# A change to a kernel

A Trainium2 kernel in raw Bass. Each change is traced through the code before it is run; then its result is given, and at the end why.

## The inputs

From the reference program:

~~~python
kernel_name = 'mk_xattn_seq_d2_seqx_r8_81db83'
~~~

The reference program's inputs, by name, type and shape:

~~~text
x: float32 [64, 64, 256]
ctx_2048: float32 [64, 64, 256]
mask_1x1xSxS2_fc1: float32 [1, 1, 64, 64]
mask_Bx1xSxS2_ff1: float32 [64, 1, 64, 64]
L0_xattn_ln1_s: float32 [256]
L0_xattn_ln1_b: float32 [256]
L0_xattn_w_qkv: float32 [256, 768]
L0_xattn_b_qkv: float32 [768]
L0_xattn_w_ao: float32 [256, 256]
L0_xattn_b_ao: float32 [256]
L0_xattn_ln2_s: float32 [256]
L0_xattn_ln2_b: float32 [256]
L0_xattn_w_q: float32 [256, 256]
L0_xattn_b_q: float32 [256]
L0_xattn_w_kv: float32 [256, 512]
L0_xattn_b_kv: float32 [512]
L0_xattn_w_co: float32 [256, 256]
L0_xattn_b_co: float32 [256]
L0_xattn_ln3_s: float32 [256]
L0_xattn_ln3_b: float32 [256]
L0_xattn_w1: float32 [256, 1024]
L0_xattn_b1: float32 [1024]
L0_xattn_w2: float32 [1024, 256]
L0_xattn_b2: float32 [256]
L1_xattn_ln1_w: float32 [256]
L1_xattn_ln1_b: float32 [256]
L1_xattn_ln2_w: float32 [256]
L1_xattn_ln2_b: float32 [256]
L1_xattn_maa_x: float32 [256]
L1_xattn_maa_w1: float32 [256, 160]
L1_xattn_maa_w2: float32 [5, 32, 256]
L1_xattn_maa_stack: float32 [1, 5, 256]
L1_xattn_time_decay: float32 [256]
L1_xattn_td_w1: float32 [256, 64]
L1_xattn_td_w2: float32 [64, 256]
L1_xattn_u: float32 [32, 8, 1]
L1_xattn_Wr: float32 [256, 256]
L1_xattn_Wk: float32 [256, 256]
L1_xattn_Wv: float32 [256, 256]
L1_xattn_Wg: float32 [256, 256]
L1_xattn_Wo: float32 [256, 256]
L1_xattn_gn_w: float32 [256]
L1_xattn_gn_b: float32 [256]
L1_xattn_ffn_maa_k: float32 [256]
L1_xattn_ffn_maa_r: float32 [256]
L1_xattn_Wfk: float32 [256, 256]
L1_xattn_Wfr: float32 [256, 256]
L1_xattn_Wfv: float32 [256, 256]
~~~

## The kernel

This version passes the check below. Parts that the changes do not touch are left out, as marked.

~~~python
import concourse.bass as bass
from concourse import mybir
from contextlib import ExitStack
import numpy as np
FP32 = mybir.dt.float32
ALU = mybir.AluOpType
ACT = mybir.ActivationFunctionType
AX = mybir.AxisListType
B, S, C = 64, 64, 256
P = 128
HALVES = C // P
TILES = B * S // P
BPT = P // S
NH, HD = 16, 16
PAIRS = NH // 2
GROUPS = P // 32
PW = 2 * HD + 2
# ... lines 18 to 20 left out
RH, RS = 32, 8
HPH = RH // HALVES
DM, DD, NMIX = 32, 64, 5
# ... lines 24 to 32 left out
def ds(t, n):
    return bass.ds(t * n, n)
def later(n):
    return not isinstance(n, int) or n > 0
class Core:
    pass
def semaphores(nc, ctx, *names):
    return [ctx.enter_context(nc.semaphore(n)) for n in names]
def col(core, name, i):
    return core.cols[:, COLS[name][0] + i:COLS[name][0] + i + 1]
def load_phase(core, dram):
    nc = core.nc
    with ExitStack() as ctx:
        loaded, prepared = semaphores(nc, ctx, "loaded", "prepared")
        block = ctx.enter_context(nc.Block())
        loads = [(core.x[:, :], dram["x"]), (core.cols[:, :], dram["cols"]), (core.ident[:, :], dram["ident"]),
                 (core.parity[:, :], dram["parity"]),
                 (core.self_mask[:, :], dram["self_mask"]), (core.cross_mask[:, :], dram["cross_mask"])]
        for name in FIRST_WEIGHTS:
            loads.append((core.weights[name][:, :], dram[name]))
        for n in range(3):
            loads.append((core.rows[:, n, :], dram["rows"][n:n + 1, :].partition_broadcast(P)))
        split = len(loads) // 2
        @block.sync
        def _(sp):
            for dst, src in loads[:split]:
                sp.dma_start(dst, src).then_inc(loaded, 16)
# ... lines 60 to 71 stand in the diff
                act.dma_start(dst, src).then_inc(loaded, 16)
        @block.vector
        def _(dve):
            dve.wait_ge(loaded, 16 * len(loads))
            for n, (q, k) in enumerate((("b_q_self", "b_k_self"), ("b_q_cross", "b_k_cross"))):
                a = COLS[q][0]
                nc.vector.tensor_scalar_mul(core.q_bias[:, n, :], core.cols[:, a:a + 2], HD ** -0.5)
                for half in range(HALVES):
                    nc.vector.tensor_scalar(core.k_bias[:, n, half, :], core.parity[:, :], col(core, k, half),
                                            None, ALU.mult)
            for bias, mask in ((core.self_bias, core.self_mask), (core.cross_bias, core.cross_mask)):
                nc.vector.tensor_scalar(bias[:, :], mask[:, :], -1.0, MASKED, ALU.add, ALU.mult)
    with ExitStack() as ctx:
        [stats_of] = semaphores(nc, ctx, "first_stats")
        block = ctx.enter_context(nc.Block())
        @block.vector
        def _(dve):
            with dve.Fori(0, TILES) as t:
                nc.vector.bn_stats(core.stats[:, ds(t, 6)], core.x[:, ds(t, C)])
def load_second_phase(core, dram):
    nc = core.nc
    with ExitStack() as ctx:
        [loaded] = semaphores(nc, ctx, "second_loaded")
# ... lines 95 to 101 left out
        def _(sp):
            for dst, src in loads[0::2]:
                sp.dma_start(dst, src).then_inc(loaded, 16)
            sp.wait_ge(loaded, 16 * len(loads))
        @block.scalar
        def _(act):
            for dst, src in loads[1::2]:
                act.dma_start(dst, src).then_inc(loaded, 16)
def norm_phase(core, name):
    nc = core.nc
    with ExitStack() as ctx:
        step, var_ready, std_ready = semaphores(nc, ctx, f"{name}_step", f"{name}_var_ready", f"{name}_std_ready")
# ... lines 114 to 118 left out
        def _(dve):
            nc.vector.tensor_tensor(a, m2_even, m2_odd, ALU.add)
            nc.vector.tensor_tensor(b, mean_even, mean_odd, ALU.subtract)
            nc.vector.tensor_tensor(core.neg_mean[:, :], mean_even, mean_odd, ALU.add).then_inc(step, 1)
            dve.wait_ge(step, 1)
            nc.vector.tensor_tensor(b, b, b, ALU.mult).then_inc(step, 1)
            dve.wait_ge(step, 2)
            nc.vector.tensor_scalar(b, b, 0.25, None, ALU.mult).then_inc(step, 1)
            dve.wait_ge(step, 3)
            nc.vector.scalar_tensor_tensor(out=c, in0=a, scalar=1.0 / C, in1=b, op0=ALU.mult,
                                           op1=ALU.add).then_inc(var_ready, 1)
            dve.wait_ge(std_ready, 1)
            nc.vector.reciprocal(core.rstd[:, :], a).then_inc(step, 1)
            dve.wait_ge(step, 4)
            nc.vector.scalar_tensor_tensor(out=core.neg_mean[:, :], in0=core.neg_mean[:, :], scalar=-0.5,
                                           in1=core.rstd[:, :], op0=ALU.mult, op1=ALU.mult)
        @block.scalar
        def _(act):
            act.wait_ge(var_ready, 1)
            nc.scalar.activation(a, c, ACT.Sqrt, bias=core.eps[:, :]).then_inc(std_ready, 1)
def attention_phase(core, cross):
    nc = core.nc
    kind = "cross" if cross else "self"
    n = int(cross)
    ln_s, ln_b = ("ln2_s", "ln2_b") if cross else ("ln1_s", "ln1_b")
    wq, q0 = (core.w["w_q"], 0) if cross else (core.w["w_qkv"], 0)
    wk, k0 = (core.w["w_kv"], 0) if cross else (core.w["w_qkv"], C)
    wv, v0 = (core.w["w_kv"], C) if cross else (core.w["w_qkv"], 2 * C)
    wo = core.w["w_co"] if cross else core.w["w_ao"]
    with ExitStack() as ctx:
# ... lines 149 to 186 stand in the diff
                    load(t)
        @block.gpsimd
        def _(pool):
            with pool.Fori(0, TILES) as t:
                pool.wait_ge(xn_ready, t + 1)
                xt = core.x[:, ds(t, C)]
# ... lines 193 to 230 stand in the diff
                        for b in range(BPT):
                            last = nc.tensor.matmul(
                                scores[b * S:(b + 1) * S, g, half * P:(half + 1) * P],
# ... lines 234 to 276 stand in the diff
            def normalise(t):
                if later(t):
# ... lines 279 to 291 stand in the diff
                    for e in range(2):
                        last = nc.scalar.activation(
                            kT[:, half, e, :], qk[:, (HALVES + half) * P:(HALVES + half + 1) * P], ACT.Identity,
                            scale=core.parity[:, e:e + 1], bias=core.k_bias[:, n, half, e:e + 1])
                last.then_inc(q_copied, 1)
            def copy_values(t):
                act.wait_ge(v_ready, t + 1)
# ... lines 299 to 404 stand in the diff
    n4 = 4
    runs, hidden = TILES // n4, F1 // P
    w1, w2 = core.w["w1"], core.w["w2"]
    with ExitStack() as ctx:
        def sb(name, shape):
            return ctx.enter_context(nc.sbuf_tensor(f"gelu_{name}", shape, FP32))
        xn = sb("xn", [P, n4, C])
        lnT = sb("lnT", [P, HALVES, n4 * P])
        hT = sb("hT", [P, hidden, n4 * P])
        tr = core.banks[0:2]
        up_banks = core.banks[2:5]
        down_banks = core.banks[5:7]
        names = ("xn_ready", "xnT_ready", "ln_ready", "up_ready", "gelu_ready", "down_ready", "x_ready", "bias_added")
        (xn_ready, xnT_ready, ln_ready, up_ready, gelu_ready, down_ready, x_ready,
         bias_added) = semaphores(nc, ctx, *(f"gelu_{s}" for s in names))
        block = ctx.enter_context(nc.Block())
        @block.gpsimd
        def _(pool):
            with pool.Fori(0, runs) as s:
                pool.wait_ge(xn_ready, s + 1)
                xs = core.x[:, ds(s, n4 * C)].rearrange("p (j c) -> p j c", j=n4)
                nc.gpsimd.tensor_tensor(xs, xs, core.rows[:, 2, :].unsqueeze(1).to_broadcast([P, n4, C]),
                                        ALU.add).then_inc(bias_added, 1)
        @block.tensor
        def _(pe):
            def transpose(s):
                pe.wait_ge(xn_ready, s + 1)
                if later(s):
                    pe.wait_ge(ln_ready, s)
                for half in range(HALVES):
                    for j in range(n4):
                        last = nc.tensor.transpose(tr[half][:, j * P:(j + 1) * P],
                                                   xn[:, j, half * P:(half + 1) * P], core.ident[:, :])
                last.then_inc(xnT_ready, 1)
            def up(s):
                pe.wait_ge(ln_ready, s + 1)
# ... lines 441 to 447 left out
            def down(s):
                pe.wait_ge(gelu_ready, s * hidden + hidden)
                if later(s):
                    pe.wait_ge(x_ready, s * n4)
# ... lines 452 to 469 left out
        def _(act):
            def copy_in(s):
                act.wait_ge(xnT_ready, s + 1)
                for half in range(HALVES):
                    last = nc.scalar.activation(lnT[:, half, :], tr[half], ACT.Identity,
                                                scale=col(core, "ln3_s", half), bias=col(core, "ln3_b", half))
                last.then_inc(ln_ready, 1)
            def gelus(s):
                if later(s):
                    act.wait_ge(down_ready, 2 * s)
                for h in range(hidden):
                    act.wait_ge(up_ready, s * hidden + h + 1)
                    nc.scalar.activation(hT[:, h, :], up_banks[h % len(up_banks)], ACT.Gelu_apprx_tanh,
                                         bias=col(core, "b1", h)).then_inc(gelu_ready, 1)
# ... lines 484 to 491 left out
        def _(dve):
            def normalise(s):
                if later(s):
                    dve.wait_ge(xnT_ready, s)
                for j in range(n4):
                    t = s * n4 + j
                    last = nc.vector.tensor_scalar(xn[:, j, :], core.x[:, ds(t, C)], core.rstd[:, ds(t, 1)],
                                                   core.neg_mean[:, ds(t, 1)], ALU.mult, ALU.add)
                last.then_inc(xn_ready, 1)
            def add_residual(s):
                for j in range(n4):
                    t = s * n4 + j
                    if j % 2 == 0:
                        dve.wait_ge(down_ready, 2 * s + j // 2 + 1)
                    if j == 0:
                        dve.wait_ge(bias_added, s + 1)
                    xt = core.x[:, ds(t, C)]
                    nc.vector.tensor_tensor(xt, down_banks[j // 2][:, (j % 2) * C:(j % 2 + 1) * C], xt,
                                            ALU.add).then_inc(x_ready, 1)
                for j in range(n4):
                    t = s * n4 + j
                    dve.wait_ge(x_ready, t + 1)
                    nc.vector.bn_stats(core.stats[:, ds(t, 6)], core.x[:, ds(t, C)])
# ... lines 515 to 529 left out
def recurrence_phase(core):
    nc = core.nc
    w = core.w
    with ExitStack() as ctx:
        def sb(name, shape):
            return ctx.enter_context(nc.sbuf_tensor(f"rec_{name}", shape, FP32))
# ... lines 536 to 556 left out
        tr, small = core.banks[0], core.banks[1]
# ... lines 558 to 563 left out
        sem = dict(zip(names, semaphores(nc, ctx, *(f"rec_{n}" for n in names))))
# ... lines 565 to 578 left out
        def _(pool):
            with pool.Fori(0, RUNS) as s:
                for m in range(NMIX):
                    pool.wait_ge(mixed_ready, s * NMIX + m + 1)
                    if m >= 2:
                        pool.wait_ge(proj_ready, s * NMIX + m - 1)
                    nc.gpsimd.tensor_tensor(
                        xm[:, m % 2, :, :].rearrange("p h (b t) -> p (h b) t", t=S),
                        mixed[:, m % 2, :, :].rearrange("p h (b t) -> p (h b) t", t=S),
                        xa[:, :, :, 1:S + 1].rearrange("p h b t -> p (h b) t"), ALU.add).then_inc(xm_ready, 1)
        @block.tensor
        def _(pe):
            def transpose(s):
                pe.wait_ge(xn_ready, s + 1)
                if later(s):
                    pe.wait_ge(bonus_sum_copied, s)
                for half in range(HALVES):
                    for c in range(CH):
                        a = half * RT + c * P
                        last = nc.tensor.transpose(tr[:, a:a + P], xn[:, c, half * P:(half + 1) * P], core.ident[:, :])
                last.then_inc(xnT_ready, 1)
# ... lines 600 to 610 left out
            def mix(s, m):
# ... lines 612 to 616 left out
                rows = slice(f * DM, (f + 1) * DM) if f < 4 else slice(0, DM)
# ... lines 618 to 622 left out
            def project(s, m):
                pe.wait_ge(xm_ready, s * NMIX + m + 1)
                if m == NW:
# ... lines 626 to 629 left out
                    last.then_inc(proj_ready, 1)
# ... lines 631 to 643 left out
                last.then_inc(proj_ready, 1)
# ... lines 645 to 672 left out
            def sum_heads(s, n):
# ... lines 674 to 677 left out
                for c in range(CH):
                    for jj in range(JG):
                        a = c * C + (half * RS + j0 + jj) * HPH
                        rows = st[:, n, jj, :, :].rearrange("p b t -> p (b t)")[:, c * P:(c + 1) * P]
# ... lines 682 to 688 left out
            def body(s, u, more, _):
                pieces = front(s + 1, 1 - u) if more else [lambda: None] * 9
                for n in range(GROUPS_R):
                    spread(s, u, n)
                    if n:
                        sum_heads(s, n - 1)
                    pieces[n]()
                sum_heads(s, GROUPS_R - 1)
                pieces[8]()
# ... lines 698 to 701 left out
        def _(act):
            def copy_in(s):
                act.wait_ge(xnT_ready, s + 1)
                if later(s):
                    act.wait_ge(xm_ready, s * NMIX)
                for half in range(HALVES):
                    last = nc.scalar.activation(xa[:, half, :, 1:S + 1],
                                                tr[:, half * RT:(half + 1) * RT].rearrange("p (b t) -> p b t", t=S),
                                                ACT.Identity, scale=col(core, "r_ln1_w", half),
                                                bias=col(core, "r_ln1_b", half))
                last.then_inc(xa_ready, 1)
# ... lines 713 to 716 left out
            def copy(s, u, m):
                act.wait_ge(proj_ready, s * NMIX + m + 1)
                bank = proj_banks[m % 2]
                if m == NW:
                    nc.scalar.activation(decay_in[:, :], tr[0:DD, 0:RT], ACT.Tanh).then_inc(decay_tanh, 1)
# ... lines 722 to 729 left out
            def decay(s, u):
                act.wait_ge(decay_ready, s + 1)
                for half in range(HALVES):
                    last = nc.scalar.activation(decay_exp[:, half * RB:(half + 1) * RB, :].rearrange("p b t -> p (b t)"),
                                                proj_banks[NV % 2][:, half * RT:(half + 1) * RT], ACT.Exp,
                                                bias=col(core, "time_decay", half))
# ... lines 736 to 756 left out
            def body(s, u, more, _):
                if more:
                    front(s + 1, 1 - u)
                square(s)
                if more:
                    tokens(s + 1)
# ... lines 763 to 766 left out
        def _(dve):
            def normalise(s):
                if later(s):
                    dve.wait_ge(xnT_ready, s)
                for c in range(CH):
                    t = s * CH + c
                    last = nc.vector.tensor_scalar(xn[:, c, :], core.x[:, ds(t, C)], core.rstd[:, ds(t, 1)],
                                                   core.neg_mean[:, ds(t, 1)], ALU.mult, ALU.add)
                last.then_inc(xn_ready, 1)
# ... lines 776 to 841 left out
            def finish(s):
                dve.wait_ge(v_tok_copied, s + 1)
                dve.wait_ge(bonus_sum_copied, s + 1)
                heads = o[:, :].rearrange("p (h j) -> p h j", j=RS)
                nc.vector.tensor_tensor(heads, v_tok[:, :].rearrange("p (h j) -> p h j", j=RS),
                                        bonus_sum[:, :].unsqueeze(2).to_broadcast([P, CH * RH, RS]),
                                        ALU.mult).then_inc(o_bonus, 1)
# ... lines 849 to 851 left out
                nc.vector.tensor_tensor(by_half, o_bank.rearrange("p (q j h) -> p q h j", q=CH * HALVES, j=RS), by_half,
                                        ALU.add).then_inc(o_ready, 1)
                dve.wait_ge(o_ready, s + 1)
                nc.vector.tensor_reduce(out=mean[:, :], in_=heads, op=ALU.add, axis=AX.X).then_inc(mean_ready, 1)
                dve.wait_ge(mean_ready, s + 1)
                nc.vector.tensor_scalar(mean[:, :], mean[:, :], 1.0 / RS, None, ALU.mult).then_inc(mean_scaled, 1)
# ... lines 858 to 861 left out
            def sum_squares(s):
                dve.wait_ge(sq_ready, s + 1)
                nc.vector.tensor_reduce(out=core.var[:, ds(s, CH * RH)], in_=o_sq[:, :].rearrange("p (h j) -> p h j", j=RS),
                                        op=ALU.add, axis=AX.X).then_inc(var_stored, 1)
            def body(s, u, more, norm):
                for n in range(GROUPS_R):
                    recur(s, u, n)
                    if more and n == 0:
                        shift(s + 1)
                    if more and n >= 2 and n < 7:
                        mix(s + 1, n - 2)
                    if n == 1 and later(s):
                        sum_squares(s - 1)
                    if norm and n == 7:
                        normalise(s + 2)
                if more:
                    make_bonus(s + 1, 1 - u)
                finish(s)
                if more:
                    gate(s + 1)
# ... lines 882 to 891 left out
def gate_phase(core):
    nc = core.nc
    with ExitStack() as ctx:
        def sb(name, shape):
            return ctx.enter_context(nc.sbuf_tensor(f"gate_{name}", shape, FP32))
# ... lines 897 to 900 left out
        tr, proj = core.banks[0], core.banks[1]
        (std_ready, rstd_ready, on_ready, onT_ready, onT_copied, y_ready, proj_ready, x_ready) = semaphores(
# ... lines 903 to 906 left out
        def _(pe):
            def transpose(s):
                pe.wait_ge(on_ready, s + 1)
                if later(s):
                    pe.wait_ge(onT_copied, s)
                for half in range(HALVES):
                    for c in range(CH):
                        a = half * RT + c * P
                        last = nc.tensor.transpose(tr[:, a:a + P], on[:, c * C + half * P:c * C + (half + 1) * P],
                                                   core.ident[:, :])
                last.then_inc(onT_ready, 1)
            def project(s):
                pe.wait_ge(y_ready, s + 1)
                if later(s):
                    pe.wait_ge(x_ready, s)
# ... lines 922 to 926 left out
                last.then_inc(proj_ready, 1)
# ... lines 928 to 935 left out
        def _(act):
            nc.scalar.activation(rstd[:, :], core.var[:, :], ACT.Sqrt, scale=1.0 / RS,
                                 bias=core.eps[:, :]).then_inc(std_ready, 1)
# ... lines 939 to 950 left out
        def _(dve):
            def scale(s):
                if later(s):
                    dve.wait_ge(onT_ready, s)
                nc.vector.tensor_tensor(on[:, :].rearrange("p (h j) -> p h j", j=RS),
                                        core.o[:, ds(s, CH * C)].rearrange("p (h j) -> p h j", j=RS),
                                        rstd[:, ds(s, CH * RH)].unsqueeze(2).to_broadcast([P, CH * RH, RS]),
                                        ALU.mult).then_inc(on_ready, 1)
            def gate(s):
                dve.wait_ge(onT_copied, s + 1)
                if later(s):
                    dve.wait_ge(proj_ready, s)
                nc.vector.scalar_tensor_tensor(out=yT[:, :], in0=onT[:, :], scalar=0.5,
                                               in1=core.gate[:, ds(s, HALVES * RT)], op0=ALU.mult,
                                               op1=ALU.mult).then_inc(y_ready, 1)
            def add_residual(s):
                dve.wait_ge(proj_ready, s + 1)
                xs = core.x[:, ds(s, CH * C)]
                nc.vector.tensor_tensor(xs, proj, xs, ALU.add).then_inc(x_ready, 1)
                dve.wait_ge(x_ready, s + 1)
                for c in range(CH):
                    t = s * CH + c
                    nc.vector.bn_stats(core.stats[:, ds(t, 6)], core.x[:, ds(t, C)])
            dve.wait_ge(std_ready, 1)
            nc.vector.reciprocal(rstd[:, :], rstd[:, :]).then_inc(rstd_ready, 1)
# ... lines 976 to 988 left out
def channel_phase(core, out):
    nc = core.nc
    w = core.w
    with ExitStack() as ctx:
        def sb(name, shape):
            return ctx.enter_context(nc.sbuf_tensor(f"ch_{name}", shape, FP32))
# ... lines 995 to 1001 left out
        tr, key, recept, value = (core.banks[i] for i in range(4))
        names = ("xn_ready xnT_ready xc_ready first_slot sx_ready mixed_ready key_ready relu_ready kk_ready recept_ready "
                 "rr_ready value_ready rv_ready out_ready stored").split()
        (xn_ready, xnT_ready, xc_ready, first_slot, sx_ready, mixed_ready, key_ready, relu_ready, kk_ready, recept_ready,
         rr_ready, value_ready, rv_ready, out_ready, stored) = semaphores(nc, ctx, *(f"ch_{n}" for n in names))
        block = ctx.enter_context(nc.Block())
        @block.sync
        def _(sp):
            with sp.Fori(0, RUNS) as s:
                sp.wait_ge(out_ready, s + 1)
                sp.dma_start(out[:, ds(s, CH * C)], core.x[:, ds(s, CH * C)]).then_inc(stored, 16)
            sp.wait_ge(stored, 16 * RUNS)
        @block.gpsimd
        def _(pool):
            def square(s):
# ... lines 1017 to 1019 left out
                nc.gpsimd.tensor_tensor(kk[:, :], relu[:, :], relu[:, :], ALU.mult).then_inc(kk_ready, 1)
# ... lines 1021 to 1024 left out
        def _(pe):
            def front(s):
                pe.wait_ge(xn_ready, s + 1)
# ... lines 1028 to 1033 left out
                last.then_inc(xnT_ready, 1)
# ... lines 1035 to 1073 left out
        def _(act):
            def copy_in(s):
                act.wait_ge(xnT_ready, s + 1)
                if later(s):
                    act.wait_ge(mixed_ready, s)
                for half in range(HALVES):
                    last = nc.scalar.activation(xc[:, half, :, 1:S + 1],
                                                tr[:, half * RT:(half + 1) * RT].rearrange("p (b t) -> p b t", t=S),
                                                ACT.Identity, scale=col(core, "r_ln2_w", half),
                                                bias=col(core, "r_ln2_b", half))
                last.then_inc(xc_ready, 1)
            def nonlinear(s):
# ... lines 1086 to 1090 left out
                if later(s):
                    act.wait_ge(out_ready, s)
# ... lines 1093 to 1101 left out
        def _(dve):
            def normalise(s):
                if later(s):
                    dve.wait_ge(xnT_ready, s)
                for c in range(CH):
                    t = s * CH + c
                    last = nc.vector.tensor_scalar(xn[:, c, :], core.x[:, ds(t, C)], core.rstd[:, ds(t, 1)],
                                                   core.neg_mean[:, ds(t, 1)], ALU.mult, ALU.add)
                last.then_inc(xn_ready, 1)
            def shift(s):
                nc.vector.tensor_copy(xc[:, :, :, 0], core.state_rows[:, 0, :, ds(s, RB)]).then_inc(first_slot, 1)
# ... lines 1113 to 1127 left out
            def finish(s):
                dve.wait_ge(value_ready, s + 1)
                dve.wait_ge(rr_ready, s + 1)
                nc.vector.tensor_tensor(rr[:, :], value, rr[:, :], ALU.mult).then_inc(rv_ready, 1)
                dve.wait_ge(rv_ready, s + 1)
                xs = core.x[:, ds(s, CH * C)]
                nc.vector.tensor_tensor(xs, rr[:, :], xs, ALU.add).then_inc(out_ready, 1)
# ... lines 1135 to 1151 left out
def build(nc, dram, out):
    core = Core()
    core.nc, core.dram = nc, dram
    with ExitStack() as ctx:
        def sb(name, shape, scope=ctx):
            return scope.enter_context(nc.sbuf_tensor(name, shape, FP32))
        def weights(table, scope):
            for k, (kb, n) in table.items():
                core.weights[k] = sb(k, [P, kb * n], scope)
                core.w[k] = core.weights[k][:, :].rearrange("p (k n) -> p k n", k=kb)
        core.weights, core.w = {}, {}
        core.x = sb("x", [P, TILES * C])
        core.cols = sb("cols", [P, NCOLS])
        core.ident = sb("ident", [P, P])
        core.stats = sb("stats", [P, TILES * 6])
        core.norm_tmp = sb("norm_tmp", [P, 3, TILES])
        core.neg_mean = sb("neg_mean", [P, TILES])
        core.rstd = sb("rstd", [P, TILES])
        core.eps = sb("eps", [P, 1])
        core.psum = ctx.enter_context(nc.psum_tensor("psum", [P, 8 * 512], FP32))
        core.banks = [core.psum[:, i * 512:(i + 1) * 512] for i in range(8)]
        with ExitStack() as first:
            core.rows = sb("rows", [P, 3, C], first)
            core.parity = sb("parity", [P, 2], first)
            core.q_bias = sb("q_bias", [P, 2, HALVES], first)
            core.k_bias = sb("k_bias", [P, 2, HALVES, 2], first)
            core.self_mask = sb("self_mask", [P, S], first)
# ... lines 1179 to 1185 stand in the diff
            attention_phase(core, False)
            norm_phase(core, "norm2")
            attention_phase(core, True)
            norm_phase(core, "norm3")
            gelu_phase(core)
        core.head_sum = sb("head_sum", [P, HPH])
        core.spread = sb("spread", [P, RS, P])
        core.maa_w2a, core.maa_w2b = sb("maa_w2a", [P, C]), sb("maa_w2b", [DM, C])
        core.td_w2 = sb("td_w2", [DD, C])
        core.state_rows = sb("state_rows", [P, 2, HALVES, B])
        core.state0 = sb("state0", [P, HALVES * RS, B])
        core.o = sb("o", [P, TILES * C])
        core.gate = sb("gate", [P, TILES * C])
        core.var = sb("var", [P, TILES * RH])
        weights(SECOND_WEIGHTS, ctx)
        load_second_phase(core, dram)
        norm_phase(core, "norm4")
        recurrence_phase(core)
        gate_phase(core)
        norm_phase(core, "norm5")
        channel_phase(core, out)
def lay_out(inputs):
# ... lines 1208 to 1211 left out
    def rows(w):
# ... lines 1213 to 1222 left out
    ctx = a["ctx_2048"]
# ... lines 1224 to 1249 left out
def kernel(**inputs):
# ... lines 1251 to 1254 left out
    dram = {k: nc.dram_tensor(f"in_{k}", v.shape, mybir.dt.from_np(v.dtype), kind="ExternalInput").ap()
# ... lines 1256 to 1260 left out
~~~

## The check

Each version is built for the chip and then run in the instruction-level simulator with its race detector on. The run must end, and the outputs must be finite and agree with the reference within bounds. A version can fail by a data race, a semaphore race, a deadlock, NaN or inf, wrong values, a read of memory that it has not written, or a refusal by the build. The simulator fills memory that was never written with NaN and refuses most reads of bytes that still belong to an earlier tile. The race detector takes semaphore waits and drains, with what follows from them, as order. Queue order serves between TensorE's matmuls and transposes, except in the row-tile case below; on another engine it does not order a compute instruction's write after an earlier compute instruction's read, whatever the distance. It also counts as data races, when nothing orders them, two engines on one PSUM bank and 32-partition quadrant, reads included; two matmuls from different row tiles of one tiling mode into one bank and quadrant; and two Pool instructions in which different Q7 cores both read or both write the same 16 partitions, the cores being counted from each operand's start partition. A wait on an engine's compute instruction covers its earlier compute instructions. Most reads of SBUF or PSUM bytes last written under another tensor's name are refused, padding included.

## Change 1, to the kernel above

~~~diff
--- before.py
+++ after.py
@@ -60,12 +60,14 @@
             sp.wait_ge(loaded, 16 * len(loads))
         @block.gpsimd
         def _(pool):
-            nc.gpsimd.memset(core.vpad[:, :, :, :], 0.0).then_inc(prepared, 1)
+            nc.gpsimd.memset(core.vpad[:, :, :], 0.0).then_inc(prepared, 1)
             nc.gpsimd.memset(core.eps[:, :], EPS).then_inc(prepared, 1)
             pool.wait_ge(prepared, 2)
-            nc.gpsimd.memset(core.vpad[0:S, :, :, 2 * HD:2 * HD + 1], 1.0).then_inc(prepared, 1)
-            nc.gpsimd.memset(core.vpad[S:P, :, :, 2 * HD + 1:PW], 1.0).then_inc(prepared, 1)
-            pool.wait_ge(prepared, 4)
+            for e in range(2):
+                for b in range(BPT):
+                    a = b * PW + 2 * HD + e
+                    nc.gpsimd.memset(core.vpad[e * S:(e + 1) * S, :, a:a + 1], 1.0).then_inc(prepared, 1)
+            pool.wait_ge(prepared, 6)
         @block.scalar
         def _(act):
             for dst, src in loads[split:]:
@@ -149,38 +151,36 @@
         def sb(name, shape):
             return ctx.enter_context(nc.sbuf_tensor(f"{kind}_{name}", shape, FP32))
         xn = sb("xn", [P, C])
-        lnT = sb("lnT", [P, HALVES, 3 * S])
+        lnT = sb("lnT", [P, HALVES, P])
         qT = sb("qT", [P, HALVES, P])
         kT = sb("kT", [P, HALVES, 2, P])
-        z = sb("z", [P, PAIRS, P])
+        z = sb("z", [P, NH, S])
+        probs = sb("probs", [P, NH * S])
         zT = sb("zT", [P, PAIRS, P])
         row_max = sb("row_max", [P, NH])
         recip = sb("recip", [P, NH])
         heads = sb("heads", [P, C])
         headsT = sb("headsT", [P, HALVES, P])
-        if cross:
-            encT = sb("encT", [P, HALVES, 3 * S])
+        encT = sb("encT", [P, HALVES, P]) if cross else None
         kvT = encT if cross else lnT
-        tr, qk, vv, oo = (core.banks[i] for i in (0, 1, 2, 7))
+        tr, qk, vv, proj = (core.banks[i] for i in (0, 1, 2, 7))
         scores = core.psum[:, 3 * 512:7 * 512].rearrange("p (g n) -> p g n", n=512)
+        outs = core.psum[:, 3 * 512:5 * 512].rearrange("p (r n) -> p r n", n=P)
         pT = core.psum[:, 5 * 512:7 * 512]
-        (xn_ready, xnT_ready, ln_ready, qk_ready, v_ready, q_copied, v_copied, scores_ready,
-         masked, biased, max_ready, shifted, probs_ready, probsT_ready, probsT_copied, out_ready,
-         recip_ready, heads_ready, headsT_ready, headsT_copied, proj_ready, x_ready, bias_added,
-         ln_repeated, enc_loaded) = semaphores(
-            nc, ctx, *(f"{kind}_{s}" for s in (
-                "xn_ready", "xnT_ready", "ln_ready", "qk_ready", "v_ready", "q_copied", "v_copied",
-                "scores_ready", "masked", "biased", "max_ready", "shifted", "probs_ready",
-                "probsT_ready", "probsT_copied", "out_ready", "recip_ready", "heads_ready",
-                "headsT_ready", "headsT_copied", "proj_ready", "x_ready", "bias_added",
-                "ln_repeated", "enc_loaded")))
+        names = ("xn_ready xnT_ready ln_ready qk_ready v_ready q_copied v_copied scores_ready masked biased max_ready "
+                 "shifted probs_ready probsT_ready probsT_copied out_ready recip_ready heads_ready headsT_ready "
+                 "headsT_copied proj_ready x_ready bias_added enc_loaded").split()
+        (xn_ready, xnT_ready, ln_ready, qk_ready, v_ready, q_copied, v_copied, scores_ready, masked, biased, max_ready,
+         shifted, probs_ready, probsT_ready, probsT_copied, out_ready, recip_ready, heads_ready, headsT_ready,
+         headsT_copied, proj_ready, x_ready, bias_added, enc_loaded) = semaphores(nc, ctx, *(f"{kind}_{s}" for s in names))
         block = ctx.enter_context(nc.Block())
+        def there(t):
+            return not isinstance(t, int) or t < TILES
         if cross:
             @block.sync
             def _(sp):
                 def load(t):
-                    sp.dma_start(encT[:, :, 0:P], core.dram["enc"][:, :, ds(t, P)]).then_inc(enc_loaded, 16)
-                    sp.dma_start(encT[:, :, P:3 * S], core.dram["enc"][:, :, bass.ds(t * P, S)]).then_inc(enc_loaded, 16)
+                    sp.dma_start(encT[:, :, :], core.dram["enc"][:, :, ds(t, P)]).then_inc(enc_loaded, 16)
                 load(0)
                 with sp.Fori(1, TILES) as t:
                     sp.wait_ge(v_ready, t)
@@ -193,38 +193,38 @@
                 nc.gpsimd.tensor_tensor(xt, xt, core.rows[:, n, :], ALU.add).then_inc(bias_added, 1)
         @block.tensor
         def _(pe):
-            def project_in(t):
+            def transpose_in(t):
                 pe.wait_ge(xn_ready, t + 1)
-                if later(t - 1):
-                    pe.wait_ge(headsT_copied, t - 1)
+                if later(t - 2):
+                    pe.wait_ge(headsT_copied, t - 2)
                 for half in range(HALVES):
                     last = nc.tensor.transpose(tr[:, half * P:(half + 1) * P], xn[:, half * P:(half + 1) * P],
                                                core.ident[:, :])
                 last.then_inc(xnT_ready, 1)
+            def project_qk(t):
                 pe.wait_ge(ln_ready, t + 1)
                 if cross:
-                    pe.wait_ge(enc_loaded, 32 * t + 32)
+                    pe.wait_ge(enc_loaded, 16 * t + 16)
                 for dst, w, c0, src in ((0, wq, q0, lnT), (HALVES, wk, k0, kvT)):
                     for half in range(HALVES):
                         for kb in range(HALVES):
                             last = nc.tensor.matmul(
                                 qk[:, (dst + half) * P:(dst + half + 1) * P],
-                                w[:, kb, c0 + half * P:c0 + (half + 1) * P], src[:, kb, 0:P],
+                                w[:, kb, c0 + half * P:c0 + (half + 1) * P], src[:, kb, :],
                                 start=(kb == 0), stop=(kb == HALVES - 1))
                 last.then_inc(qk_ready, 1)
+            def project_v(t):
                 if later(t):
                     pe.wait_ge(v_copied, t)
-                if not cross:
-                    pe.wait_ge(ln_repeated, t + 1)
-                for j in range(2):
-                    for kb in range(HALVES):
-                        last = nc.tensor.matmul(vv[:, j * C:(j + 1) * C], kvT[:, kb, j * S:j * S + P],
-                                                wv[:, kb, v0:v0 + C], start=(kb == 0), stop=(kb == HALVES - 1))
+                for kb in range(HALVES):
+                    last = nc.tensor.matmul(vv[:, 0:C], kvT[:, kb, :], wv[:, kb, v0:v0 + C],
+                                            start=(kb == 0), stop=(kb == HALVES - 1))
                 last.then_inc(v_ready, 1)
             def score(t):
                 pe.wait_ge(q_copied, t + 1)
-                if later(t):
-                    pe.wait_ge(probsT_copied, t)
+                if later(t - 1):
+                    pe.wait_ge(heads_ready, t - 1)
+                    pe.wait_ge(probsT_copied, t - 1)
                 for half in range(HALVES):
                     for g in range(GROUPS):
                         rows = slice(32 * g, 32 * (g + 1))
@@ -234,43 +234,61 @@
                                 qT[rows, half, b * S:(b + 1) * S],
                                 kT[rows, half, :, b * S:(b + 1) * S], start=True, stop=True)
                 last.then_inc(scores_ready, 1)
+            def transpose_probs(t):
+                pe.wait_ge(probs_ready, t + 1)
+                if there(t + 1):
+                    pe.wait_ge(masked, t + 2)
+                for pair in range(PAIRS):
+                    last = nc.tensor.transpose(pT[:, pair * P:(pair + 1) * P], probs[:, pair * P:(pair + 1) * P],
+                                               core.ident[:, :])
+                last.then_inc(probsT_ready, 1)
             def attend(t):
-                pe.wait_ge(probs_ready, t + 1)
-                for pair in range(PAIRS):
-                    last = nc.tensor.transpose(pT[:, pair * P:(pair + 1) * P], z[:, pair, :], core.ident[:, :])
-                last.then_inc(probsT_ready, 1)
                 pe.wait_ge(probsT_copied, t + 1)
                 pe.wait_ge(v_copied, t + 1)
-                if later(t):
-                    pe.wait_ge(x_ready, t)
                 for pair in range(PAIRS):
-                    for b in range(BPT):
-                        last = nc.tensor.matmul(oo[b * S:(b + 1) * S, pair * PW:(pair + 1) * PW],
-                                                zT[:, pair, b * S:(b + 1) * S], core.vpad[:, b, pair, :],
-                                                start=True, stop=True)
+                    last = nc.tensor.matmul(outs[:, pair, 0:BPT * PW], zT[:, pair, :], core.vpad[:, pair, :],
+                                            start=True, stop=True)
                 last.then_inc(out_ready, 1)
-            def project_out(t):
+            def transpose_heads(t):
                 pe.wait_ge(heads_ready, t + 1)
                 for half in range(HALVES):
                     last = nc.tensor.transpose(tr[:, half * P:(half + 1) * P], heads[:, half * P:(half + 1) * P],
                                                core.ident[:, :])
                 last.then_inc(headsT_ready, 1)
+            def project_out(t):
                 pe.wait_ge(headsT_copied, t + 1)
+                if later(t):
+                    pe.wait_ge(x_ready, t)
                 for kb in range(HALVES):
-                    last = nc.tensor.matmul(oo[:, 0:C], headsT[:, kb, :], wo[:, kb, :],
+                    last = nc.tensor.matmul(proj[:, 0:C], headsT[:, kb, :], wo[:, kb, :],
                                             start=(kb == 0), stop=(kb == HALVES - 1))
                 last.then_inc(proj_ready, 1)
-            project_in(0)
+            def body(t):
+                if there(t + 1):
+                    score(t + 1)
+                if there(t + 2):
+                    transpose_in(t + 2)
+                if later(t):
+                    project_out(t - 1)
+                transpose_probs(t)
+                if there(t + 2):
+                    project_qk(t + 2)
+                attend(t)
+                if there(t + 2):
+                    project_v(t + 2)
+                transpose_heads(t)
+            transpose_in(0)
+            project_qk(0)
+            project_v(0)
             score(0)
-            def body(t):
-                project_in(t + 1)
-                attend(t)
-                score(t + 1)
-                project_out(t)
+            transpose_in(1)
+            project_qk(1)
+            project_v(1)
             body(0)
-            with pe.Fori(1, TILES - 1) as t:
+            with pe.Fori(1, TILES - 2) as t:
                 body(t)
-            attend(TILES - 1)
+            body(TILES - 2)
+            body(TILES - 1)
             project_out(TILES - 1)
         @block.scalar
         def _(act):
@@ -279,13 +297,18 @@
                     act.wait_ge(xnT_ready, t)
                 nc.scalar.activation(xn[:, :], core.x[:, ds(t, C)], ACT.Identity, scale=core.rstd[:, ds(t, 1)],
                                      bias=core.neg_mean[:, ds(t, 1)]).then_inc(xn_ready, 1)
-            def copy_in(t):
+            def copy_ln(t):
                 act.wait_ge(xnT_ready, t + 1)
-                for half in range(HALVES):
-                    last = nc.scalar.activation(lnT[:, half, 0:P], tr[:, half * P:(half + 1) * P], ACT.Identity,
+                if later(t):
+                    act.wait_ge(v_ready, t)
+                for half in range(HALVES):
+                    last = nc.scalar.activation(lnT[:, half, :], tr[:, half * P:(half + 1) * P], ACT.Identity,
                                                 scale=col(core, ln_s, half), bias=col(core, ln_b, half))
                 last.then_inc(ln_ready, 1)
+            def copy_qk(t):
                 act.wait_ge(qk_ready, t + 1)
+                if later(t):
+                    act.wait_ge(scores_ready, t)
                 for half in range(HALVES):
                     nc.scalar.activation(qT[:, half, :], qk[:, half * P:(half + 1) * P], ACT.Identity,
                                          scale=HD ** -0.5, bias=core.q_bias[:, n, half:half + 1])
@@ -299,106 +322,123 @@
                 if later(t):
                     act.wait_ge(out_ready, t)
                 for e in range(2):
-                    rows = slice(e * S, (e + 1) * S)
                     for b in range(BPT):
-                        j = (b + e) % 2
+                        a = b * PW + e * HD
                         last = nc.scalar.activation(
-                            core.vpad[rows, b, :, e * HD:(e + 1) * HD],
-                            vv[rows, j * C:(j + 1) * C].rearrange("p (r e d) -> p r e d", r=PAIRS, e=2)[:, :, e, :],
+                            core.vpad[e * S:(e + 1) * S, :, a:a + HD],
+                            vv[b * S:(b + 1) * S, 0:C].rearrange("p (r e d) -> p r e d", r=PAIRS, e=2)[:, :, e, :],
                             ACT.Copy)
                 last.then_inc(v_copied, 1)
             def exps(t):
                 act.wait_ge(shifted, t + 1)
-                nc.scalar.activation(z[:, :, :], z[:, :, :], ACT.Exp).then_inc(probs_ready, 1)
+                if later(t):
+                    act.wait_ge(probsT_ready, t)
+                nc.scalar.activation(probs[:, :], z[:, :, :].rearrange("p h k -> p (h k)"),
+                                     ACT.Exp).then_inc(probs_ready, 1)
             def copy_probs(t):
                 act.wait_ge(probsT_ready, t + 1)
+                if later(t):
+                    act.wait_ge(out_ready, t)
                 for j in range(2):
                     last = nc.scalar.activation(zT[:, j * PAIRS // 2:(j + 1) * PAIRS // 2, :],
                                                 pT[:, j * 512:(j + 1) * 512], ACT.Copy)
                 last.then_inc(probsT_copied, 1)
             def copy_heads(t):
                 act.wait_ge(headsT_ready, t + 1)
+                if later(t):
+                    act.wait_ge(proj_ready, t)
                 for half in range(HALVES):
                     last = nc.scalar.activation(headsT[:, half, :], tr[:, half * P:(half + 1) * P], ACT.Identity,
                                                 bias=col(core, f"b_v_{kind}", half))
                 last.then_inc(headsT_copied, 1)
-            def body(t, more):
-                copy_in(t + 1)
+            def body(t):
+                if there(t + 2):
+                    copy_ln(t + 2)
                 copy_probs(t)
-                if more:
-                    normalise(t + 2)
-                copy_values(t + 1)
+                if there(t + 2):
+                    copy_qk(t + 2)
+                if there(t + 3):
+                    normalise(t + 3)
+                if there(t + 1):
+                    exps(t + 1)
+                    copy_values(t + 1)
                 copy_heads(t)
-                exps(t + 1)
             normalise(0)
-            copy_in(0)
+            copy_ln(0)
+            copy_qk(0)
             copy_values(0)
             normalise(1)
+            copy_ln(1)
+            copy_qk(1)
+            normalise(2)
             exps(0)
-            body(0, True)
-            with act.Fori(1, TILES - 2) as t:
-                body(t, True)
-            body(TILES - 2, False)
-            copy_probs(TILES - 1)
-            copy_heads(TILES - 1)
+            body(0)
+            with act.Fori(1, TILES - 3) as t:
+                body(t)
+            for t in range(TILES - 3, TILES):
+                body(t)
         @block.vector
         def _(dve):
-            def softmax_shift(t):
-                mask, bias = ((m[:, ds(t, S)] for m in (core.cross_mask, core.cross_bias)) if cross
-                              else (core.self_mask[:, :], core.self_bias[:, :]))
+            def apply_mask(t):
+                mask = core.cross_mask[:, ds(t, S)] if cross else core.self_mask[:, :]
                 dve.wait_ge(scores_ready, t + 1)
+                if later(t):
+                    dve.wait_ge(probs_ready, t)
                 for half in range(HALVES):
                     last = nc.vector.tensor_tensor(
-                        z[:, half * GROUPS:(half + 1) * GROUPS, :].rearrange("p g (e k) -> p g e k", e=2),
+                        z[:, half * PAIRS:(half + 1) * PAIRS, :].rearrange("p (g e) k -> p g e k", e=2),
                         scores[:, :, half * P:(half + 1) * P].rearrange("p g (e k) -> p g e k", e=2),
                         mask.unsqueeze(1).unsqueeze(1).to_broadcast([P, GROUPS, 2, S]), ALU.mult)
                 last.then_inc(masked, 1)
+            def subtract_max(t):
+                bias = core.cross_bias[:, ds(t, S)] if cross else core.self_bias[:, :]
                 dve.wait_ge(masked, t + 1)
-                by_head = z[:, :, :].rearrange("p r (e k) -> p (r e) k", e=2)
-                nc.vector.tensor_tensor(by_head, by_head, bias.unsqueeze(1).to_broadcast([P, NH, S]),
+                nc.vector.tensor_tensor(z[:, :, :], z[:, :, :], bias.unsqueeze(1).to_broadcast([P, NH, S]),
                                         ALU.add).then_inc(biased, 1)
                 dve.wait_ge(biased, t + 1)
-                nc.vector.tensor_reduce(out=row_max[:, :], in_=by_head, op=ALU.max, axis=AX.X).then_inc(max_ready, 1)
+                nc.vector.tensor_reduce(out=row_max[:, :], in_=z[:, :, :], op=ALU.max, axis=AX.X).then_inc(max_ready, 1)
                 dve.wait_ge(max_ready, t + 1)
-                nc.vector.tensor_tensor(by_head, by_head, row_max[:, :].unsqueeze(2).to_broadcast([P, NH, S]),
+                nc.vector.tensor_tensor(z[:, :, :], z[:, :, :], row_max[:, :].unsqueeze(2).to_broadcast([P, NH, S]),
                                         ALU.subtract).then_inc(shifted, 1)
-            def repeat(t):
-                if not cross:
-                    dve.wait_ge(ln_ready, t + 1)
-                    if later(t):
-                        dve.wait_ge(v_ready, t)
-                    nc.vector.tensor_copy(lnT[:, :, P:3 * S], lnT[:, :, 0:S]).then_inc(ln_repeated, 1)
             def divide(t):
                 dve.wait_ge(out_ready, t + 1)
-                pairs = oo[:, 0:PAIRS * PW].rearrange("p (r n) -> p r n", n=PW)
-                nc.vector.reciprocal(recip[:, :].rearrange("p (r e) -> p r e", e=2),
-                                     pairs[:, :, 2 * HD:PW]).then_inc(recip_ready, 1)
+                for b in range(BPT):
+                    rows = slice(b * S, (b + 1) * S)
+                    last = nc.vector.reciprocal(recip[rows, :].rearrange("p (r e) -> p r e", e=2),
+                                                outs[rows, :, b * PW + 2 * HD:(b + 1) * PW])
+                last.then_inc(recip_ready, 1)
                 dve.wait_ge(recip_ready, t + 1)
                 if later(t):
                     dve.wait_ge(headsT_ready, t)
-                nc.vector.tensor_tensor(
-                    heads[:, :].rearrange("p (r e d) -> p r e d", e=2, d=HD),
-                    pairs[:, :, 0:2 * HD].rearrange("p r (e d) -> p r e d", e=2),
-                    recip[:, :].rearrange("p (r e) -> p r e", e=2).unsqueeze(3).to_broadcast([P, PAIRS, 2, HD]),
-                    ALU.mult).then_inc(heads_ready, 1)
+                for b in range(BPT):
+                    rows = slice(b * S, (b + 1) * S)
+                    last = nc.vector.tensor_tensor(
+                        heads[rows, :].rearrange("p (r e d) -> p r e d", e=2, d=HD),
+                        outs[rows, :, b * PW:b * PW + 2 * HD].rearrange("p r (e d) -> p r e d", e=2),
+                        recip[rows, :].rearrange("p (r e) -> p r e", e=2).unsqueeze(3).to_broadcast([S, PAIRS, 2, HD]),
+                        ALU.mult)
+                last.then_inc(heads_ready, 1)
             def add_residual(t):
                 xt = core.x[:, ds(t, C)]
                 dve.wait_ge(proj_ready, t + 1)
                 dve.wait_ge(bias_added, t + 1)
-                nc.vector.tensor_tensor(xt, oo[:, 0:C], xt, ALU.add).then_inc(x_ready, 1)
+                nc.vector.tensor_tensor(xt, proj[:, 0:C], xt, ALU.add).then_inc(x_ready, 1)
                 dve.wait_ge(x_ready, t + 1)
                 nc.vector.bn_stats(core.stats[:, ds(t, 6)], xt)
-            repeat(0)
-            softmax_shift(0)
             def body(t):
-                repeat(t + 1)
+                if there(t + 1):
+                    apply_mask(t + 1)
+                if later(t):
+                    add_residual(t - 1)
+                if there(t + 1):
+                    subtract_max(t + 1)
                 divide(t)
-                softmax_shift(t + 1)
-                add_residual(t)
+            apply_mask(0)
+            subtract_max(0)
             body(0)
             with dve.Fori(1, TILES - 1) as t:
                 body(t)
-            divide(TILES - 1)
+            body(TILES - 1)
             add_residual(TILES - 1)
 def gelu_phase(core):
     nc = core.nc
@@ -1179,7 +1219,7 @@
             core.self_bias = sb("self_bias", [P, S], first)
             core.cross_mask = sb("cross_mask", [P, TILES * S], first)
             core.cross_bias = sb("cross_bias", [P, TILES * S], first)
-            core.vpad = sb("vpad", [P, BPT, PAIRS, PW], first)
+            core.vpad = sb("vpad", [P, PAIRS, BPT * PW], first)
             weights(FIRST_WEIGHTS, first)
             load_phase(core, dram)
             norm_phase(core, "norm1")
~~~

### Trace

1. The hunks, in order.
- Load phase: `core.vpad` is set as three dims; four memsets of one column replace two; the `prepared` target goes from 4 to 6.
- Attention buffers: `lnT` and `encT` shrink to P columns, `z` becomes [P, NH, S], `probs` is new, `oo` (bank 7) becomes `proj`, `outs` is a view of banks 3 and 4; `ln_repeated` goes; one encoder DMA per tile.
- TensorE: the helpers are split, and the loop runs two tiles ahead for inputs and one ahead for scores.
- ScalarE: the copies are split, `exps` writes `probs`, and new waits appear.
- VectorE: `apply_mask` and `subtract_max` are split, `repeat` goes, and `divide` works per half of the partitions.
- `vpad` becomes [P, PAIRS, BPT * PW].

2. `vpad`. Old bytes per partition are 2·8·34·4 = 2176; new are 8·68·4 = 2176. The ones go to columns `a = b * PW + 2 * HD + e`, which are 32, 33, 66 and 67, on partitions `e * S`. Increments: zero fill 1, eps 1, four column memsets, total 6, equal to the wait. The zero fill is ordered before the ones by `pool.wait_ge(prepared, 2)`. The four memsets touch different bytes.

3. Space. `probs` adds 4096 bytes; `lnT` loses 512 and `encT` loses 512. Growth in the cross pass is 3072 bytes. The weight tables are left out, so no total can be formed.

4. Is the attend product right? `zT[:, pair, :]` has partitions (e, key) and columns (b, token). `vpad[:, pair, :]` holds 68 columns, 34 for each b. Output rows of b use columns from b * 34, and `divide` reads exactly `outs[rows, :, b * PW ...]`. The row sums come from the ones at b * 34 + 32 + e. Eight pairs at 128 columns each fill two banks, and 68 columns never cross one. The values agree. `copy_values` reads `vv[b * S...]` and writes partitions `e * S`: 64 partitions starting at 0 or 64 on both sides. The Trainium skill's SBUF page takes an operand's partitions from its own dim 0, so each side has its own start.

5. Shape of `z`. Head = half·8 + 2g + e; `z[:, half * PAIRS:(half + 1) * PAIRS, :]` takes 8 heads and splits as (g e). `probs[:, pair * P...]` is then heads 2·pair and 2·pair + 1, as `zT` expects.

6. Score banks in a middle trip. In `body(t)`, `score(t + 1)` writes banks 3 to 6. Earlier contents: scores of tile t (read by `apply_mask(t)`), `outs` of t−1 (read by `divide(t - 1)`), `pT` of t−1 (read by `copy_probs(t - 1)`). `heads_ready >= t` covers the second and `probsT_copied >= t` the third. For the first, `transpose_probs(t - 1)` had `pe.wait_ge(masked, t + 2)`, whose value for that trip is t + 1. So for t = 5, masked reached 6 in trip 4, before `score(6)`. A middle trip is ordered.

7. Score banks in the first trip: what orders `score(1)` after `apply_mask(0)`? `body(0)` begins with `score(1)`. `transpose_probs(-1)` does not exist, so no wait on `masked` precedes it. Inside, `if later(t - 1):` is `later(0)`, with `return not isinstance(n, int) or n > 0`, hence false. Only `pe.wait_ge(q_copied, 2)` remains.

8. Does `q_copied >= 2` carry the order indirectly? ScalarE's list is `normalise(0)`, `copy_ln(0)`, `copy_qk(0)`, `copy_values(0)`, `normalise(1)`, `copy_ln(1)`, `copy_qk(1)`, `normalise(2)`, `exps(0)`. The second increment is in `copy_qk(1)`, which waits for `qk_ready` 2 and `scores_ready` 1, both from TensorE. `copy_ln(1)` waits for `xnT_ready` 2 and `v_ready` 1, also TensorE's. The first wait of ScalarE on VectorE in this phase is `shifted` in `exps(0)`, after `copy_qk(1)`.

9. The TensorE prologue gives no other path. `transpose_in(1)` waits for `xn_ready` 2 (ScalarE) and skips `headsT_copied`, since `later(-1)` is false. `project_qk(1)` waits for `ln_ready` 2; `project_v(1)` for `v_copied` 1. All are ScalarE's. In the self pass there is no encoder load. No chain from VectorE's `apply_mask(0)` reaches `score(1)`.

10. Consequence: `apply_mask(0)` starts once `scores_ready` is 1 and reads `scores[:, :, ...]` in banks 3 to 6 over all 128 partitions. `score(1)` writes `scores[b * S:(b + 1) * S, g, ...]`, the same bytes, with nothing between. The write may land before or during the read. The Trainium skill's PSUM page names a TensorE write against a VectorE read on one bank and quadrant as a collision that must be guarded by semaphore. The removed line `pe.wait_ge(probsT_copied, t)` under `later(t)` used to cover tile 1, because the copy of tile 0's probabilities follows its masking.

11. Other banks. `tr`: `transpose_in(t + 2)` follows `headsT_copied >= t`, and `transpose_heads(t)` follows `project_qk(t + 2)`, which waited for `ln_ready`. In the last trips `project_out(t - 1)` supplies `headsT_copied`. `qk`: `project_qk(t + 2)` follows `score(t + 1)`, which waited `q_copied >= t + 2`. `vv`: guarded by `v_copied`. `proj`: guarded by `x_ready`. These close.

12. SBUF reuse. `lnT` is guarded by `v_ready`, `qT`/`kT` by `scores_ready`, `zT` and `vpad` by `out_ready`, `probs` by `probsT_ready`, `headsT` by `proj_ready`, `z` by `probs_ready`, `heads` by `headsT_ready`. For `recip`, `out_ready` t + 1 follows `score(t + 1)`, hence `heads_ready` t for t ≥ 1, so the old reads are finished. `encT`: each load waits `v_ready >= t`, and one DMA adds 16 to match `16 * t + 16`.

13. Deadlock? Trip t: `transpose_probs(t)` needs masked t + 2, from `score(t + 1)` issued earlier. VectorE's `add_residual(t - 1)` needs `project_out(t - 1)`, issued before `transpose_probs(t)`. `exps(t + 1)` then needs `subtract_max(t + 1)`, which follows it. `project_v(t + 2)` needs `copy_values(t + 1)`, which needs `attend(t)`, issued earlier. No cycle. At t = 31, `there(32)` drops the wait and the advance work.

14. Weighing: one fault stands, the unordered overwrite of tile 0's scores by `score(1)` in the first trip of the self pass, repeated in the cross pass. It is missing on every schedule as an ordering, so a detector that counts only waits and drains, with what follows from them, should report it before outputs are compared. Forecast: a data race on PSUM banks 3 to 6 between TensorE's `score(1)` and VectorE's `apply_mask(0)`.

Verdict before the run: it fails with a data race (chance of passing: 4 in 100).

### Result

The version failed with a data race.

~~~text
PsumBankConflict: PSUM bank conflict (core 0): PE WRITE(psum) and the earlier DVE READ(psum) both use PSUM bank 3, partitions 0-31, and nothing orders them: the earlier instruction is DVE instruction #50 and engine PE is only synchronized with DVE instructions through #48.
Prior Instruction I-630 : DVE TensorTensor out=[dt.float32@self_z_set+512:[[1024, 128], [1, 512]]] in=[dt.float32@psum_set+1664:[[4096, 128], [512, 4], [1, 128]], dt.float32@self_mask_set:[[64, 128], [0, 4], [0, 2], [1, 64]]] op=AluOpType.mult  update:S[self_masked]++1
Current Instruction I-244 :  PE Matmult wait:S[self_q_copied]>=2 out=[dt.float32@psum_set+1536:[[4096, 64], [1, 128]]] in=[dt.float32@self_kT_set:[[512, 32], [128, 2], [1, 64]], dt.float32@self_qT_set:[[256, 32], [1, 64]]] start_tensor_calc=True stop_tensor_calc=True tile_size=(32, 64) tile_position=(0, 0) 
~~~

## Trying a fix

Steps 7 to 10 found it. PE's write under `self_q_copied` >= 2 is `score(1)`, in bank 3, partitions 0-31. DVE instruction #50 is the half 1 read in `apply_mask(0)`, which increments `self_masked`. PE is synchronized with DVE only through #48, so `score(1)` needs a wait on `masked`.

~~~diff
--- before.py
+++ after.py
@@ -223,4 +223,6 @@
             def score(t):
                 pe.wait_ge(q_copied, t + 1)
+                if later(t):
+                    pe.wait_ge(masked, t)
                 if later(t - 1):
                     pe.wait_ge(heads_ready, t - 1)
~~~

`masked` reaches 1 with the last of the two reads in `apply_mask(0)`, which needs only `scores_ready` 1 from `score(0)`, so the wait closes the race in both passes without a cycle. Later trips repeat an order that `transpose_probs` already has. No bytes or semaphores are added. The remaining risk is a fault in the other reordered buffers that this early stop hid; the waits on `tr`, `outs`, `pT`, `z` and `vpad` recount cleanly. Chance of passing: 88 in 100.

The patched version passed the check.

The pass confirms that the printed version needs no more than this wait, and it finds no fault behind the first in the simulator; the patched version was not run on a chip. The patch cures the fault. It gives up only the overlap of `score(1)` with `apply_mask(0)`; from tile 2 on the order already stood. One `pe.wait_ge(masked, 1)` before TensorE's `body(0)` would also do.

## Why change 1 failed

The Trainium skill's PSUM page gives the rule: a TensorE write and a VectorE read on one bank and 32-partition quadrant need a semaphore between them. Before the change, `pe.wait_ge(probsT_copied, t)` under `later(t)` supplied it for tile 1, since tile 0's probabilities are copied after its masking.

A chip has the same hazard: the page says such an overlap raises `PSUM_COLLISION` and mostly returns wrong data. Whether the two overlap in time was not run.

The trace in hindsight. The forecast was right. Step 7 decided it, and steps 8 and 9 closed the indirect paths.

Step 12 is false at the last tile: "`out_ready` t + 1 follows `score(t + 1)`". TILES is 64 · 64 / 128 = 32, so at t = 31 there is no `score(32)`. The reuse of `recip` is covered there by `transpose_heads(30)`, which waits for `heads_ready` 31 before `attend(31)`.

The pass of the patched version settles the doubts on space (step 3), the values (steps 4 and 5), the other buffers (steps 11 and 12) and deadlock (step 13), for the simulator. The repeat in the cross pass was not reached in the failing version.

To carry over. When a guard in a software pipeline moves from `later(t)` to `later(t - 1)`, list the first tile that now skips it and find what orders that tile's write after the previous tile's read of the same buffer.
